# A change to a kernel

A Trainium2 kernel in Tile for eight cores. Each change is traced through the code before it is run; then its result is given, and at the end why.

## The inputs

From the reference program:

~~~python
kernel_name = 'mk_seq_postln_d1_jaxref_r4_e78b05'
~~~

The reference program's inputs, by name, type and shape, before any split over the cores:

~~~text
L0_attn_x: bfloat16 [2, 4096, 256]
L0_attn_w_q: bfloat16 [256, 256]
L0_attn_w_k: bfloat16 [256, 256]
L0_attn_w_v: bfloat16 [256, 256]
L0_attn_g_q: bfloat16 [16]
L0_attn_g_k: bfloat16 [16]
L0_attn_w_o: bfloat16 [256, 256]
L0_attn_b_o: bfloat16 [256]
L0_attn_gamma: bfloat16 [256]
L0_attn_beta: bfloat16 [256]
L0_ffn_w_gate: bfloat16 [704, 256]
L0_ffn_w_up: bfloat16 [704, 256]
L0_ffn_w_down: bfloat16 [256, 704]
~~~

## The kernel

This version passes the check below.

~~~python
import concourse.bass as bass
from concourse import mybir
from contextlib import ExitStack
F = mybir.dt.float32
B = mybir.dt.bfloat16
H = mybir.dt.float16
I32 = mybir.dt.int32
ACTF = mybir.ActivationFunctionType
ALU = mybir.AluOpType
AX = mybir.AxisListType
ET = mybir.EngineType
SHARP = 15.0
THR = 0.27
NT = 32
SLACK = 0.6
WARM = 0.62
DUTY = 1150.0
MAGIC = 1.5 * 2.0**22
CHUNKS = ((0, 512), (512, 256), (768, 128), (896, 128))
SEGS = ((0,), (1,), (2,), (3,), (4, 5), (6, 7))
class Sched:
    def __init__(self):
        self.now = 0.0
        self.free = dict(dve=0.0, pool=0.0, pe=0.0, act=0.0)
        self.pm = 0.0
        self.holder = None
        self.credit = 0.0
        self.tasks = []
        self.limit = dict(proj=2, quant=2)
    def add(self, gen, kind=None, gate=None):
        t = [gen, 0.0, None, kind, gate]
        t[2] = next(gen)
        self.tasks.append(t)
        return t
    def live(self):
        seen = {}
        for t in list(self.tasks):
            if t[4] and not t[4]():
                continue
            seen[t[3]] = seen.get(t[3], 0) + 1
            if seen[t[3]] <= self.limit.get(t[3], 1):
                yield t
    def blocked(self, t):
        return t[2][1] in (1, 2) and self.holder is not None
    def _issue(self, t):
        chain, flag = t[2]
        start = max(self.now, t[1])
        if flag in (1, 2):
            start = max(start, self.pm)
        for e, c in chain:
            if e == "pe":
                self.credit += c * 1100.0
                c *= WARM
            start = max(start, self.free[e]) + c
            self.free[e] = start
            start += 0.12
        if flag in (1, 3):
            self.pm = start
        if flag == 2:
            self.holder = t
        if flag == 3:
            self.holder = None
        t[1] = start
        try:
            t[2] = next(t[0])
        except StopIteration:
            self.tasks.remove(t)
            print('DBG done', t[0].__name__, round(self.now,1), round(t[1],1), flush=True)
    def step(self, dt, pe):
        self.free["pe"] = max(self.free["pe"], self.now) + pe
        n = 0
        progress = True
        while progress and n < 6:
            progress = False
            for t in self.live():
                if self.blocked(t):
                    continue
                chain, flag = t[2]
                first = chain[0][0] if chain else None
                ready = t[1]
                if flag in (1, 2):
                    ready = max(ready, self.pm)
                if first == "pe":
                    if ready > self.free["pe"] + 0.05:
                        continue
                    if self.free["pe"] + chain[0][1] * WARM > self.now + dt + SLACK:
                        continue
                    if any(self.free[e] > self.now + 1.6 for e, _ in chain[1:]):
                        continue
                elif first is not None:
                    if ready > max(self.now, self.free[first]) + 0.2 or self.free[first] > self.now + 1.2:
                        continue
                self._issue(t)
                n += 1
                progress = True
                break
        self.now += dt
    def force(self, t):
        print('DBG force', round(self.now,1), t[0].__name__, t[0].gi_frame.f_lineno, 'ready', round(t[1],1), t[2], {k:round(v,1) for k,v in self.free.items()}, flush=True)
        if self.blocked(t):
            t = self.holder
        self.now = max(self.now, t[1], self.pm if t[2][1] in (1, 2) else 0.0)
        self._issue(t)
    def drain(self, until=None):
        while self.tasks and (until is None or until in self.tasks):
            best = None
            for t in self.live():
                if self.blocked(t):
                    continue
                r = max(t[1], self.pm if t[2][1] in (1, 2) else 0.0, self.now)
                if best is None or r < best[0] - 1e-9:
                    best = (r, t)
            self.now = max(self.now, best[0])
            self._issue(best[1])
def input_shard_spec():
    return {"L0_attn_x": ("core_a", None, None)}
def kernel(tc, ins, outs):
    nc = tc.nc
    out = outs[0]
    V, S, G, T = nc.vector, nc.scalar, nc.gpsimd, nc.tensor
    with ExitStack() as es:
        cp = es.enter_context(tc.sbuf_pool(name="const", bufs=1))
        wk = es.enter_context(tc.sbuf_pool(name="work", bufs=2))
        mp = es.enter_context(tc.sbuf_pool(name="mod", bufs=5))
        psS = es.enter_context(tc.psum_pool(name="psS", bufs=2))
        psA = es.enter_context(tc.psum_pool(name="psA", bufs=1))
        psM = es.enter_context(tc.psum_pool(name="psM", bufs=1))
        es.enter_context(tc.manual_schedule(engines={ET.PE, ET.Activation, ET.DVE, ET.Pool, ET.SP}))
        xs = ins["L0_attn_x"][0, :, :]
        xb = cp.tile([128, NT, 256], B, name="xb", tag="big")
        xTh = [cp.tile([128, 2, 2048], B, name=f"xT{i}", tag=f"xT{i}") for i in range(2)]
        xo = cp.tile([128, 8, 256], B, name="xo")
        xoT = cp.tile([128, 2, 1024], B, name="xoT")
        wraw = cp.tile([128, 3, 2, 256], B, name="wraw")
        gam = cp.tile([128, 2], B, name="gam")
        bet = cp.tile([128, 2], B, name="bet")
        grow = cp.tile([128, 2, 16], B, name="grow")
        bo = cp.tile([128, 256], B, name="bo")
        wo = cp.tile([128, 4, 256], B, name="wo")
        pre = cp.tile([128, 1], F, name="pre")
        def load_xb(b, eng):
            rows = xs[512 * b : 512 * b + 512, :]
            eng.dma_start(out=xb[:, 4 * b : 4 * b + 4, :], in_=rows.rearrange("(t p) d -> p t d", p=128))
        def load_xT(b, eng):
            for k in range(2):
                o = 512 * (b % 4)
                eng.dma_start_transpose(out=xTh[b // 4][:, k, o : o + 512], in_=xs[512 * b : 512 * b + 512, 128 * k : 128 * k + 128])
        def xT(b):
            return xTh[b // 4][:, :, 512 * (b % 4) : 512 * (b % 4) + 512]
        def load_w(i, n, eng):
            eng.dma_start(out=wraw[:, i], in_=ins["L0_attn_w_" + n][:, :].rearrange("(k p) n -> p k n", p=128))
        def load_xo(q0, nq, eng):
            rows = xs[bass.ds((pid % 4) * 1024 + q0, nq), :]
            eng.dma_start(out=xo[:, q0 // 128 : (q0 + nq) // 128, :], in_=rows.rearrange("(t p) d -> p t d", p=128))
        def load_xoT(q0, nq, eng):
            for k in range(2):
                eng.dma_start_transpose(out=xoT[:, k, q0 : q0 + nq], in_=xs[bass.ds((pid % 4) * 1024 + q0, nq), 128 * k : 128 * k + 128])
        G.dma_start(out=gam[:], in_=ins["L0_attn_gamma"][:].rearrange("(k p) -> p k", p=128))
        G.dma_start(out=bet[:], in_=ins["L0_attn_beta"][:].rearrange("(k p) -> p k", p=128))
        load_xb(0, S)
        load_w(1, "k", S)
        load_xT(0, S)
        pid = nc.sync.partition_id()
        load_xo(*CHUNKS[0], nc.sync)
        load_w(0, "q", nc.sync)
        load_xoT(*CHUNKS[0], nc.sync)
        load_w(2, "v", nc.sync)
        for i, n in enumerate(("q", "k")):
            nc.sync.dma_start(out=grow[:, i, :], in_=ins["L0_attn_g_" + n][:].unsqueeze(0).to_broadcast((128, 16)))
        wkeep = wraw[:, 0].rearrange("p k n -> p (k n)")
        for b in range(1, 8):
            load_xb(b, nc.sync)
            load_xT(b, nc.sync)
        wov = ins["L0_attn_w_o"][:, :].rearrange("(b j e d) n -> j d b e n", b=2, j=4, e=2, d=16)
        for c in CHUNKS[1:]:
            load_xo(*c, nc.sync)
            load_xoT(*c, nc.sync)
        nc.sync.dma_start(out=bo[:], in_=ins["L0_attn_b_o"][:].unsqueeze(0).to_broadcast((128, 256)))
        idb = cp.tile([128, 128], B, name="idb")
        idh = cp.tile([128, 128], H, name="idh")
        idf = cp.tile([128, 128], F, name="idf")
        bm = cp.tile([128, 8], F, name="bm")
        mk = cp.tile([128, 2], F, name="mk")
        gamf = cp.tile([128, 2], F, name="gamf")
        wqk = cp.tile([128, 2, 2, 256], B, name="wqk")
        betb = cp.tile([128, 2, 128], B, name="betb")
        bias = cp.tile([128, 2, 256], B, name="bias")
        Gk = cp.tile([128, 8], H, name="Gk")
        Gq = cp.tile([128, 2, 4, 32], H, name="Gq")
        Vp = cp.tile([128, NT, 2, 144], B, name="Vp")
        V.memset(pre[:], 0.0)
        S.activation(pre[:], pre[:], ACTF.Sigmoid)
        G.memset(idf[:], 0.0)
        G.affine_select(out=idf[:], in_=idf[:], compare_op=ALU.not_equal, fill=1.0, base=0, pattern=[[-1, 128]], channel_multiplier=1)
        V.tensor_copy(idb[:], idf[:])
        V.tensor_copy(idh[:], idf[:])
        cb = cp.tile([128, 2, 256], F, name="cb", tag="fa")
        Cg = cp.tile([128, 2, 256], B, name="Cg")
        G.memset(cb[:], -1.0 / 256)
        for k in range(2):
            G.affine_select(out=cb[:, k, :], in_=cb[:, k, :], compare_op=ALU.not_equal, fill=255.0 / 256, base=128 * k, pattern=[[-1, 256]], channel_multiplier=1)
        G.tensor_copy(gamf[:], gam[:])
        for k in range(2):
            G.tensor_scalar(Cg[:, k, :], cb[:, k, :], gamf[:, k : k + 1], 0.0, ALU.mult, ALU.add)
        for k in range(2):
            G.tensor_copy(betb[:, k, :], bet[:, k : k + 1].to_broadcast((128, 128)))
        G.memset(bm[:], 1.0)
        G.affine_select(out=bm[:], in_=bm[:], compare_op=ALU.is_ge, fill=0.0, base=0, pattern=[[-16, 8]], channel_multiplier=1)
        G.affine_select(out=bm[:], in_=bm[:], compare_op=ALU.is_ge, fill=0.0, base=15, pattern=[[16, 8]], channel_multiplier=-1)
        def late_memsets():
            G.memset(Vp[:, :, :, 128:144], 0.0)
            G.memset(wo[:], 0.0)
            for j in range(4):
                for b in range(2):
                    nc.sync.dma_start(out=wo[32 * j : 32 * j + 16, 2 * b : 2 * b + 2, :], in_=wov[j, :, b])
        def consts2():
            m16 = cp.tile([128, 16], F, name="m16")
            gqf = cp.tile([128, 2], F, name="gqf")
            g1 = cp.tile([128, 2, 16], F, name="g1")
            gqm = cp.tile([128, 8], F, name="gqm")
            def pool_part():
                G.tensor_scalar(gqm[:], bm[:], gqf[:, 0:1], 0.0, ALU.mult, ALU.add)
                for e in range(2):
                    src = gqm[:].rearrange("p (j e) -> p j e", e=2)[:, :, e : e + 1]
                    G.tensor_copy(Gq[:, e], src.to_broadcast((128, 4, 32)))
            return [
                lambda: V.tensor_reduce(mk[:, 0:1], bm[:].rearrange("p (j e) -> p j e", e=2)[:, :, 0], axis=AX.X, op=ALU.add),
                lambda: V.tensor_reduce(mk[:, 1:2], bm[:].rearrange("p (j e) -> p j e", e=2)[:, :, 1], axis=AX.X, op=ALU.add),
                lambda: V.tensor_reduce(m16[:], idf[:].rearrange("p (h d) -> p d h", h=8), axis=AX.X, op=ALU.add),
                lambda: V.tensor_tensor(g1[:], grow[:], m16[:].unsqueeze(1).to_broadcast((128, 2, 16)), ALU.mult),
                lambda: V.tensor_reduce(gqf[:], g1[:], axis=AX.X, op=ALU.add),
                lambda: V.tensor_scalar(Gk[:], bm[:], gqf[:, 1:2], None, ALU.mult),
                pool_part,
            ]
        kT = cp.tile([128, 2, 4096], H, name="kT")
        qm = cp.tile([128, 2, 2, 1024], H, name="qm")
        gq = cp.tile([128, 4, 1024], B, name="gq")
        wgT = cp.tile([128, 2, 2, 704], B, name="wgT")
        wdT = cp.tile([128, 6, 256], B, name="wdT")
        late = {}
        def rsqrt_ops(dst, src, n, tag):
            t1 = wk.tile([128, n], F, name="rs1", tag="rs1" + tag)
            t2 = wk.tile([128, n], F, name="rs2", tag="rs2" + tag)
            ops = [
                lambda: V.tensor_scalar(t1[:].bitcast(I32), src.bitcast(I32), 1, None, ALU.logical_shift_right),
                lambda: V.tensor_scalar(t1[:].bitcast(I32), t1[:].bitcast(I32), -1.0, float(0x5F1FFFF9), ALU.mult, ALU.add),
            ]
            for it, (c0, c1) in enumerate(((-0.703952253, 1.68191391), (-0.5, 1.5))):
                ops += [
                    lambda: V.tensor_tensor(t2[:], t1[:], t1[:], ALU.mult),
                    lambda c0=c0: V.scalar_tensor_tensor(t2[:], t2[:], c0, src, ALU.mult, ALU.mult),
                    lambda c1=c1, it=it: V.scalar_tensor_tensor(dst if it == 1 else t1[:], t2[:], c1, t1[:], ALU.add, ALU.mult),
                ]
            return ops
        def rsqrt(*a):
            for op in rsqrt_ops(*a):
                op()
        def sigma_ops(mv, n, tag, sig, fl):
            ve = wk.tile([128, n], F, name="ve", tag="ve" + tag)
            rs = wk.tile([128, n], F, name="rstd", tag="rstd" + tag)
            return (
                [lambda: V.tensor_scalar(ve[:], mv[:, :, 1], 1e-5, None, ALU.add)]
                + rsqrt_ops(rs[:], ve[:], n, "ln" + tag)
                + [lambda: V.tensor_tensor(sig, ve[:], rs[:], ALU.mult), lambda: V.tensor_scalar(fl, ve[:], 1e-24, None, ALU.mult)]
            )
        def ln_stats(src, n, tag):
            st = wk.tile([128, n, 6], F, name="st", tag="st" + tag)
            mv = wk.tile([128, n, 2], F, name="mv", tag="mv" + tag)
            for i in range(n):
                V.bn_stats(st[:, i, :], src[i])
            for i in range(n):
                V.bn_aggr(mv[:, i, :], st[:, i, :])
            return mv
        def ln_rstd(mv, n, tag):
            ve = wk.tile([128, n], F, name="ve", tag="ve" + tag)
            V.tensor_scalar(ve[:], mv[:, :, 1], 1e-5, None, ALU.add)
            rs = wk.tile([128, n], F, name="rstd", tag="rstd" + tag)
            rsqrt(rs[:], ve[:], n, "ln" + tag)
            return rs
        def quant(dst, src, ng):
            n = ng * 16
            am = wk.tile([128, ng], F, name="am", tag="am")
            sc = wk.tile([128, ng], F, name="scl", tag="scl")
            inv = wk.tile([128, ng], F, name="inv", tag="inv")
            a = wk.tile([128, n], F, name="qa", tag="qa")
            p = wk.tile([128, n], F, name="qp", tag="qp")
            g3 = lambda ap: ap.rearrange("p (g k) -> p g k", k=16)
            u = n / 960.0
            yield [("dve", 2 * u + 0.4 + ng * 0.0084)], 0
            V.tensor_reduce(am[:], g3(src), axis=AX.X, op=ALU.max, apply_absolute_value=True)
            V.tensor_scalar(sc[:], am[:], (1.0 + 2.0**-22) / 6.0, 1e-12, ALU.mult, ALU.max)
            V.reciprocal(inv[:], sc[:])
            V.tensor_tensor(g3(a[:]), g3(src), inv[:].unsqueeze(2).to_broadcast((128, ng, 16)), ALU.mult)
            yield [("dve", 2 * u + 0.3)], 0
            V.tensor_scalar(p[:].bitcast(I32), a[:].bitcast(I32), 0x7F800000, None, ALU.bitwise_and)
            V.tensor_scalar(p[:], p[:], 1.0, MAGIC, ALU.max, ALU.mult)
            V.tensor_tensor(a[:], a[:], p[:], ALU.add)
            yield [("dve", 2 * u + 0.2)], 0
            V.tensor_tensor(a[:], a[:], p[:], ALU.subtract)
            V.tensor_tensor(g3(dst), g3(a[:]), sc[:].unsqueeze(2).to_broadcast((128, ng, 16)), ALU.mult)
        done = set()
        c2 = lambda ap: ap.rearrange("p a t c -> p (a t c)")
        hd = lambda ap: ap.rearrange("p a t (h d) -> p (a t h) d", d=16)
        def sigma(sf, src, nt):
            yield [("dve", 0.45 * nt)], 0
            mv = ln_stats([src[:, i, :] for i in range(nt)], nt, "p")
            yield [("dve", 2.0)], 0
            for op in sigma_ops(mv, nt, "p", sf[:, 0, :nt], sf[:, 1, :nt]):
                op()
        def norm2(kh, parts, nt):
            kb = wk.tile([128, 2, nt, 128], F, name="kb", tag="kb")
            h = (nt + 1) // 2
            for pi, (xT, sf, w, b) in enumerate(parts):
                cs = slice(128 * b, 128 * b + 128)
                for lo, hi in ((0, h), (h, nt)) if nt > 1 else ((0, 1),):
                    fin = hi == nt
                    yield [("pe", 0.214 * (hi - lo) + 0.05)] + ([("dve", 0.05 + 0.2 * nt)] if fin else []), (3 if nt > 1 else 1) if fin else 2
                    if lo == 0:
                        pk = psM.tile([128, 4, 128], F, name="pk", tag="pm")
                    for i in range(lo, hi):
                        for k in range(2):
                            T.matmul(pk[:, i, :], lhsT=xT[:, k, 128 * i : 128 * i + 128], rhs=wqk[:, w, k, cs], start=(k == 0), stop=(k == 1))
                for i in range(nt):
                    V.scalar_tensor_tensor(kb[:, pi, i, :], bias[:, w, cs], sf[:, 0, i : i + 1], pk[:, i, :], ALU.mult, ALU.add)
            sq = wk.tile([128, 2, nt, 128], F, name="sq", tag="sq", bufs=1)
            yield [("pool", 0.2 + 0.56 * nt)], 0
            G.tensor_tensor(c2(sq[:]), c2(kb[:]), c2(kb[:]), ALU.mult)
            yield from unit(kh, kb, sq, [p[1] for p in parts], nt)
        def unit(kh, kb, sq, sfs, nt):
            n2 = wk.tile([128, 64], F, name="n2", tag="n2")
            rn = wk.tile([128, 64], F, name="rn", tag="rn")
            nh = 16 * nt
            yield [("dve", 0.1 + 0.27 * nt)], 0
            V.tensor_reduce(n2[:, :nh], hd(sq[:]), axis=AX.X, op=ALU.add)
            yield [("dve", 1.9)], 0
            norm_floor(n2, sfs, nt)
            rsqrt(rn[:, :nh], n2[:, :nh], nh, "n")
            yield [("pool", 0.2 + 0.56 * nt)], 0
            G.tensor_tensor(hd(kh[:]), hd(kb[:]), rn[:, :nh].unsqueeze(2).to_broadcast((128, nh, 16)), ALU.mult)
        def norm_floor(n2, sfs, nt):
            for pi, sf in enumerate(sfs):
                v = n2[:, 8 * nt * pi : 8 * nt * pi + 8 * nt].rearrange("p (t h) -> p t h", h=8)
                V.tensor_tensor(v, v, sf[:, 1, :nt].unsqueeze(2).to_broadcast((128, nt, 8)), ALU.max)
        def put(kh, pi, nt, is_q, tok0, b):
            n = 128 * nt
            yield [("pe", 0.107 * nt + 0.05), ("dve", (0.25 + 0.28 * nt) if is_q else (0.12 + 0.07 * nt))], 1
            pt = psM.tile([128, 512], H, name="pt", tag="pm")
            for i in range(nt):
                T.transpose(pt[:, 128 * i : 128 * i + 128], kh[:, pi, i, :], idh[:])
            if is_q:
                for e in range(2):
                    V.tensor_scalar(qm[:, b, e, tok0 : tok0 + n], pt[:, :n], mk[:, e : e + 1], None, ALU.mult)
                done.add(("q", tok0, b))
            else:
                V.tensor_copy(kT[:, b, tok0 : tok0 + n], pt[:, :n])
        def vpart(xT, b, t0):
            nt = 4
            cs = slice(128 * b, 128 * b + 128)
            yield [("pe", 0.2), ("act", 0.2), ("dve", 0.1)], 1
            pg = psM.tile([128, 4, 8], F, name="pg", tag="pm")
            for i in range(nt):
                T.matmul(pg[:, i, :], lhsT=kT[:, b, 128 * (t0 + i) : 128 * (t0 + i) + 128], rhs=Gk[:], start=True, stop=True)
            gk = wk.tile([128, 4, 8], F, name="gk", tag="gk")
            S.activation(gk[:], pg[:], ACTF.Sigmoid)
            V.tensor_scalar(gk[:], gk[:], 0.75, 0.25, ALU.mult, ALU.add)
            for lo, hi in ((0, 2), (2, 4)):
                yield [("pe", 0.48)] + ([("dve", 0.68)] if lo else []), 3 if lo else 2
                if lo == 0:
                    pv = psM.tile([128, 4, 128], F, name="pv", tag="pm")
                for i in range(lo, hi):
                    for k in range(2):
                        T.matmul(pv[:, i, :], lhsT=xT[:, k, 128 * i : 128 * i + 128], rhs=wraw[:, 2, k, cs], start=(k == 0), stop=(k == 1))
            vmul(t0, b, pv, gk)
        def vmul(t0, b, pv, gk):
            V.tensor_tensor(
                Vp[:, t0 : t0 + 4, b, 0:128].rearrange("p t (h d) -> p t h d", d=16),
                pv[:].rearrange("p t (h d) -> p t h d", d=16),
                gk[:].unsqueeze(3).to_broadcast((128, 4, 8, 16)),
                ALU.mult,
            )
            done.add((t0 // 4, b))
        def projk(blk):
            src = xb[:, 4 * blk : 4 * blk + 4, :]
            sf = wk.tile([128, 2, 4], F, name="sf", tag="sf")
            yield from sigma(sf, src, 4)
            kh = wk.tile([128, 2, 4, 128], H, name="kh", tag="kh")
            yield from norm2(kh, [(xT(blk), sf, 1, 0), (xT(blk), sf, 1, 1)], 4)
            for b in range(2):
                yield from put(kh, b, 4, False, 512 * blk, b)
                yield from vpart(xT(blk), b, 4 * blk)
        def projq(q0, nq):
            nt = nq // 128
            sf = wk.tile([128, 2, 4], F, name="sf", tag="sf")
            yield from sigma(sf, xo[:, q0 // 128 : q0 // 128 + nt, :], nt)
            kh = wk.tile([128, 2, nt, 128], H, name="kh", tag="kh")
            x_ = xoT[:, :, q0 : q0 + nq]
            yield from norm2(kh, [(x_, sf, 0, 0), (x_, sf, 0, 1)], nt)
            for b in range(2):
                yield from put(kh, b, nt, True, q0, b)
            yield from gateq(q0, nq)
        def second(xTs, sfs, kb, sq):
            kh = wk.tile([128, 2, 4, 128], H, name="kh", tag="kh")
            yield from unit(kh, kb, sq, sfs, 4)
            yield from put(kh, 0, 4, False, 0, 1)
            yield from put(kh, 1, 4, True, 0, 1)
            yield from vpart(xTs[0], 1, 0)
        def gateq(q0, nq):
            for b in range(2):
                for e in range(2):
                    yield [("pe", 0.45), ("act", 0.5), ("dve", 0.4)], 1
                    pg = psM.tile([128, 512], F, name="pgq", tag="pm")
                    T.matmul(pg[:, :nq], lhsT=Gq[:, e].rearrange("p j d -> p (j d)"), rhs=qm[:, b, e, q0 : q0 + nq], start=True, stop=True)
                    sg = wk.tile([128, 512], F, name="sg", tag="sg", bufs=1)
                    S.activation(sg[:, :nq], pg[:, :nq], ACTF.Sigmoid)
                    V.tensor_scalar(gq[:, 2 * b + e, q0 : q0 + nq], sg[:, :nq], 0.75, 0.25, ALU.mult, ALU.add)
            done.add(("gq", q0))
        def startup():
            A = psS.tile([128, 3, 512], F, name="ps", tag="ps")
            Bt = psS.tile([128, 3, 512], F, name="ps", tag="ps")
            pm = psM.tile([128, 512], F, name="pm", tag="pm")
            pv = psA.tile([128, 4, 128], F, name="acc", tag="acc")
            src = [xb[:, 0:4, :], xo[:, 0:4, :]]
            xTs = [xT(0), xoT[:, :, 0:512]]
            sfs = [wk.tile([128, 2, 4], F, name="sf", tag="sf") for _ in range(2)]
            for a in range(2):
                pw = (A, Bt)[a][:, 2, :].rearrange("p (k n) -> p k n", k=2)
                for ko in range(2):
                    for k in range(2):
                        T.matmul(pw[:, ko, :], lhsT=Cg[:, k, 128 * ko : 128 * ko + 128], rhs=wraw[:, 1 - a, k, :], start=(k == 0), stop=(k == 1))
                S.activation(wqk[:, 1 - a], pw, ACTF.Copy)
            for i in (1, 0):
                for k in range(2):
                    T.matmul(pm[:, 256 * i : 256 * i + 256], lhsT=betb[:, k, :], rhs=wraw[:, i, k, :], start=(k == 0), stop=(k == 1))
            S.activation(bias[:], pm[:].rearrange("p (i n) -> p i n", i=2), ACTF.Copy)
            mvk = ln_stats([src[0][:, i, :] for i in range(4)], 4, "s")
            st = wk.tile([128, 4, 6], F, name="st", tag="stq")
            mvq = wk.tile([128, 4, 2], F, name="mv", tag="mvq")
            ok = sigma_ops(mvk, 4, "s", sfs[0][:, 0], sfs[0][:, 1])
            oq = sigma_ops(mvq, 4, "p", sfs[1][:, 0], sfs[1][:, 1])
            other = [lambda i=i: V.bn_stats(st[:, i, :], src[1][:, i, :]) for i in range(4)]
            other += [lambda i=i: V.bn_aggr(mvq[:, i, :], st[:, i, :]) for i in range(4)]
            while ok or other:
                if ok:
                    ok.pop(0)()
                if other:
                    other.pop(0)()
            diag = wk.tile([128, 8, 128], B, name="diag", tag="h")
            for i in range(4):
                G.tensor_scalar(diag[:, i, :], idb[:], sfs[0][:, 0, i : i + 1], 0.0, ALU.mult, ALU.add)
            c2ops = consts2()
            for op in oq:
                op()
                if c2ops:
                    c2ops.pop(0)()
            for i in range(4):
                G.tensor_scalar(diag[:, 4 + i, :], idb[:], sfs[1][:, 0, i : i + 1], 0.0, ALU.mult, ALU.add)
            for op in c2ops:
                op()
            late_memsets()
            sq = wk.tile([128, 2, 4, 128], F, name="sq", tag="sq", bufs=1)
            kh = wk.tile([128, 2, 4, 128], H, name="kh", tag="kh")
            n2 = wk.tile([128, 64], F, name="n2", tag="n2")
            rn = wk.tile([128, 64], F, name="rn", tag="rn")
            nops = []
            for a in range(2):
                w = 1 - a
                pk = A[:, a, :].rearrange("p (t c) -> p t c", c=128)
                for i in range(4):
                    for k in range(2):
                        T.matmul(pk[:, i, :], lhsT=xTs[a][:, k, 128 * i : 128 * i + 128], rhs=wqk[:, w, k, 0:128], start=(i == 0 and k == 0), stop=False)
                for i in range(4):
                    T.matmul(pk[:, i, :], lhsT=diag[:, 4 * a + i, :], rhs=bias[:, w, 0:128], start=False, stop=(i == 3))
                S.activation(sq[:, a], pk, ACTF.Square)
                cs = slice(32 * a, 32 * a + 32)
                nops.append(
                    [
                        lambda a=a, cs=cs: V.tensor_reduce(n2[:, cs], sq[:, a].rearrange("p t (h d) -> p (t h) d", d=16), axis=AX.X, op=ALU.add),
                        lambda a=a, cs=cs: norm_floor(n2[:, cs], [sfs[a]], 4),
                    ]
                    + rsqrt_ops(rn[:, cs], n2[:, cs], 32, f"n{a}")
                    + [
                        lambda a=a, cs=cs: V.tensor_tensor(
                            kh[:, a].rearrange("p t (h d) -> p (t h) d", d=16),
                            A[:, a, :].rearrange("p (h d) -> p h d", d=16),
                            rn[:, cs].unsqueeze(2).to_broadcast((128, 32, 16)),
                            ALU.mult,
                        )
                    ]
                )
            for op in nops[0][:7]:
                op()
            nops[0] = nops[0][7:]
            while nops[0] or nops[1]:
                for o in nops:
                    if o:
                        o.pop(0)()
            kb2 = wk.tile([128, 2, 4, 128], F, name="kb", tag="kb")
            sq2 = wk.tile([128, 2, 4, 128], F, name="kb", tag="kb")
            for a in range(2):
                w = 1 - a
                pk = Bt[:, a, :].rearrange("p (t c) -> p t c", c=128)
                for i in range(4):
                    for k in range(2):
                        T.matmul(pk[:, i, :], lhsT=xTs[a][:, k, 128 * i : 128 * i + 128], rhs=wqk[:, w, k, 128:256], start=(i == 0 and k == 0), stop=False)
                for i in range(4):
                    T.matmul(pk[:, i, :], lhsT=diag[:, 4 * a + i, :], rhs=bias[:, w, 128:256], start=False, stop=(i == 3))
                S.activation(sq2[:, a], pk, ACTF.Square)
                S.activation(kb2[:, a], pk, ACTF.Copy)
            for i in range(4):
                for k in range(2):
                    T.matmul(pv[:, i, :], lhsT=xTs[0][:, k, 128 * i : 128 * i + 128], rhs=wraw[:, 2, k, 0:128], start=(k == 0), stop=(k == 1))
            for a in range(2):
                pt = (A, Bt)[a][:, 2, :].bitcast(H)
                for i in range(4):
                    T.transpose(pt[:, 128 * i : 128 * i + 128], kh[:, a, i, :], idh[:])
                if a == 0:
                    S.activation(kT[:, 0, 0:512], pt[:, 0:512], ACTF.Copy)
                else:
                    V.tensor_scalar(qm[:, 0, 0, 0:512], pt[:, 0:512], mk[:, 0:1], None, ALU.mult)
                    V.tensor_scalar(qm[:, 0, 1, 0:512], pt[:, 0:512], mk[:, 1:2], None, ALU.mult)
            pg = psM.tile([128, 4, 8], F, name="pg", tag="pm")
            for i in range(4):
                T.matmul(pg[:, i, :], lhsT=kT[:, 0, 128 * i : 128 * i + 128], rhs=Gk[:], start=True, stop=True)
            gk = wk.tile([128, 4, 8], F, name="gk", tag="gk")
            S.activation(gk[:], pg[:], ACTF.Sigmoid)
            V.tensor_scalar(gk[:], gk[:], 0.75, 0.25, ALU.mult, ALU.add)
            vmul(0, 0, pv, gk)
            done.add(("q", 0, 0))
            return xTs, sfs, kb2, sq2
        def weight_prep():
            yield [], 0
            wgr = cp.tile([128, 2, 6, 256], B, name="wgr", tag="xT0")
            G.memset(wgr[64:128, :, 5, :], 0.0)
            for i, n in enumerate(("gate", "up")):
                w = ins["L0_ffn_w_" + n]
                nc.sync.dma_start(out=wgr[:, i, 0:5, :], in_=w[0:640, :].rearrange("(t p) d -> p t d", p=128))
                nc.sync.dma_start(out=wgr[0:64, i, 5, :], in_=w[640:704, :])
            wgq = cp.tile([128, 2, 6, 256], B, name="wgq", tag="s6")
            for i in range(2):
                for t in range(0, 6, 2):
                    yield from quant(wgq[:, i, t : t + 2, :].rearrange("p t d -> p (t d)"), wgr[:, i, t : t + 2, :].rearrange("p t d -> p (t d)"), 32)
                for k in range(2):
                    yield [("pe", 0.7), ("dve", 0.6)], 1
                    pw = psM.tile([128, 768], B, name="pw", tag="pm")
                    for t in range(6):
                        T.transpose(pw[:, 128 * t : 128 * t + 128], wgq[:, i, t, 128 * k : 128 * k + 128], idb[:])
                    V.tensor_copy(wgT[:, i, k, :], pw[:, 0:704])
            done.add("wg")
        def weight_prep2():
            yield [], 0
            wd2 = cp.tile([128, 2, 2, 704], B, name="wd2", tag="xT1")
            wdr, wdq = wd2[:, 0], wd2[:, 1]
            nc.sync.dma_start(out=wdr, in_=ins["L0_ffn_w_down"][:, :].rearrange("(t p) d -> p t d", p=128))
            for t in range(2):
                yield from quant(wdq[:, t, 0:352], wdr[:, t, 0:352], 22)
                yield from quant(wdq[:, t, 352:704], wdr[:, t, 352:704], 22)
            for t in range(2):
                yield [("pe", 0.7), ("dve", 0.8)], 1
                pw = psM.tile([128, 6, 128], B, name="pw2", tag="pm")
                for i in range(6):
                    r = 128 if i < 5 else 64
                    T.transpose(pw[0:r, i, :], wdq[:, t, 128 * i : 128 * i + r], idb[:])
                V.tensor_copy(wdT[:, 0:5, 128 * t : 128 * t + 128], pw[:, 0:5, :])
                V.tensor_copy(wdT[0:64, 5, 128 * t : 128 * t + 128], pw[0:64, 5, :])
            done.add("wd")
        def ffn_tile(fz, q0, ti, yo, yi):
            for lo in (0, 2):
                yield [("pe", 0.48)] + ([("dve", 0.95)] if lo else []), 3 if lo else 2
                if lo == 0:
                    po = psM.tile([128, 256], F, name="po", tag="pm")
                for g in (lo, lo + 1):
                    T.matmul(po[:], lhsT=fz[:, g, 128 * ti : 128 * ti + 128], rhs=wo[:, g, :], start=(g == 0), stop=(g == 3))
            y = wk.tile([128, 256], F, name="y", tag="y")
            V.tensor_tensor(y[:], po[:], late["xr"][:, q0 // 128 + ti, :], ALU.add)
            mv = ln_stats([y[:]], 1, "a")
            yield [("dve", 1.8)], 0
            rs = ln_rstd(mv, 1, "a")
            x1 = wk.tile([128, 256], F, name="x1", tag="x1")
            V.tensor_scalar(x1[:], y[:], mv[:, 0, 0:1], rs[:, 0:1], ALU.subtract, ALU.mult)
            xq = wk.tile([128, 256], B, name="xq", tag="xq")
            yield from quant(xq[:], x1[:], 16)
            yield [("pe", 0.25), ("dve", 0.3)], 1
            px = psM.tile([128, 2, 128], B, name="pxq", tag="pm")
            for k in range(2):
                T.transpose(px[:, k, :], xq[:, 128 * k : 128 * k + 128], idb[:])
            xqT = wk.tile([128, 2, 128], B, name="xqT", tag="xqT")
            V.tensor_copy(xqT[:], px[:])
            h = wk.tile([128, 704], F, name="h", tag="h")
            for hf in range(2):
                fs = slice(352 * hf, 352 * hf + 352)
                yield [("pe", 0.6), ("act", 0.4), ("dve", 0.5)], 1
                pgt = psM.tile([128, 352], F, name="pgt", tag="pm")
                for k in range(2):
                    T.matmul(pgt[:], lhsT=xqT[:, k, :], rhs=wgT[:, 0, k, fs], start=(k == 0), stop=(k == 1))
                sg = wk.tile([128, 352], F, name="sgf", tag="sgf")
                S.activation(sg[:], pgt[:], ACTF.Sigmoid)
                V.tensor_tensor(sg[:], pgt[:], sg[:], ALU.mult)
                yield [("pe", 0.6), ("dve", 0.5)], 1
                put_ = psM.tile([128, 352], F, name="put", tag="pm")
                for k in range(2):
                    T.matmul(put_[:], lhsT=xqT[:, k, :], rhs=wgT[:, 1, k, fs], start=(k == 0), stop=(k == 1))
                V.tensor_tensor(h[:, fs], put_[:], sg[:], ALU.mult)
            hq = wk.tile([128, 704], B, name="hq", tag="hq")
            for hf in range(2):
                fs = slice(352 * hf, 352 * hf + 352)
                yield from quant(hq[:, fs], h[:, fs], 22)
            yield [("pe", 0.7), ("dve", 0.8)], 1
            ph = psM.tile([128, 6, 128], B, name="ph", tag="pm")
            for i in range(6):
                r = 128 if i < 5 else 64
                T.transpose(ph[0:r, i, :], hq[:, 128 * i : 128 * i + r], idb[:])
            hT = wk.tile([128, 6, 128], B, name="hT", tag="hT")
            V.tensor_copy(hT[:, 0:5, :], ph[:, 0:5, :])
            V.tensor_copy(hT[0:64, 5, :], ph[0:64, 5, :])
            for lo in (0, 2, 4):
                yield [("pe", 0.48)] + ([("dve", 0.95)] if lo == 4 else []), {0: 2, 2: 0, 4: 3}[lo]
                if lo == 0:
                    pd = psM.tile([128, 256], F, name="pd", tag="pm")
                for i in (lo, lo + 1):
                    r = 128 if i < 5 else 64
                    T.matmul(pd[:], lhsT=hT[0:r, i, :], rhs=wdT[0:r, i, :], start=(i == 0), stop=(i == 5))
            y2 = wk.tile([128, 256], F, name="y2", tag="y2")
            V.tensor_tensor(y2[:], pd[:], x1[:], ALU.add)
            mv = ln_stats([y2[:]], 1, "b")
            yield [("dve", 1.8)], 0
            rs = ln_rstd(mv, 1, "b")
            V.tensor_scalar(yo[:, yi, :], y2[:], mv[:, 0, 0:1], rs[:, 0:1], ALU.subtract, ALU.mult)
            late[q0] -= 1
            if late[q0] == 0:
                send(yo, q0, late["nt", q0])
        ov = out[:, :, :].rearrange("b (s n) d -> (b s) n d", s=4)
        def make_xr():
            xr = late["xr"] = cp.tile([128, 8, 256], F, name="xr", tag="fa")
            for i in range(8):
                yield [("pool", 0.65)], 0
                G.tensor_tensor(xr[:, i, :], xo[:, i, :], bo[:], ALU.add)
        def send(yo, q0, nt):
            every = cp.tile([128, 8, nt * 256], B, name=f"ev{q0}", tag="big")
            with tc.collective(replica_groups=[list(range(8))], shared_outs=[every[:]], sems=1) as cc:
                (recv,) = cc.sems
                cc.remote_dma_broadcast_einops(every[:], yo[:].rearrange("p t d -> p (t d)"), remote_sem=recv, repeat="R p f -> S p R f")
                cc.wait_inc(recv, 16, acquire=[every[:]])
            for r in range(8):
                nc.sync.dma_start(
                    out=ov[r, q0 : q0 + 128 * nt, :].rearrange("(t p) d -> p t d", p=128),
                    in_=every[:, r, :].rearrange("p (t d) -> p t d", d=256),
                )
        def post(fz, q0, nq):
            nt = nq // 128
            if q0 == 0:
                sc.add(make_xr(), "quant")
            yo = cp.tile([128, nt, 256], B, name=f"yo{q0}")
            late[q0] = late["nt", q0] = nt
            for ti in range(nt):
                sc.add(ffn_tile(fz, q0, ti, yo, ti), "quant", lambda: "wg" in done and "wd" in done)
        sc = Sched()
        first = startup()
        need = {}
        t2 = sc.add(second(*first), "proj")
        need[(0, 1)] = need[("q", 0, 1)] = t2
        for b in range(1, 8):
            need[(b, 0)] = need[(b, 1)] = sc.add(projk(b), "proj")
        sc.add(gateq(*CHUNKS[0]), "gate")
        for q0, nq in CHUNKS[1:]:
            need[("q", q0, 0)] = need[("q", q0, 1)] = need[("gq", q0)] = sc.add(projq(q0, nq), "proj")
        sc.add(weight_prep(), "wprep", lambda: all((b, 1) in done for b in range(4)))
        sc.add(weight_prep2(), "wprep", lambda: all((b, 1) in done for b in range(8)))
        quads = []
        state = dict(i=0, ready=0.0, acc=None)
        def require(key):
            while key not in done and key in need:
                assert need[key] in sc.tasks, key
                sc.force(need[key])
        def value_quad():
            q = quads[0]
            if q["last"] > state["i"] - 2 and not q.get("flush"):
                return False
            if q["first"]:
                if state["ready"] > sc.now and not q.get("flush"):
                    return False
                state["acc"] = psA.tile([128, 512], F, name="acc", tag="acc")
            acc = state["acc"]
            quads.pop(0)
            nq, b, e, ts = q["nq"], q["g"] // 2, q["g"] % 2, q["ts"]
            for u, t in enumerate(ts):
                for j in range(4):
                    m, sl = q["m"][j]
                    T.matmul(acc[32 * j : 32 * j + 32, :nq], lhsT=Vp[:, t, b, 32 * j + 16 * e : 32 * j + 16 * e + 32], rhs=m[:, sl, nq * u : nq * u + nq], start=(q["first"] and u == 0), stop=(q["end"] and u == len(ts) - 1))
            if q["end"]:
                q["evac"](acc)
                sc.free["dve"] = max(sc.free["dve"], sc.now + 1.2) + 0.65
                state["ready"] = sc.free["dve"] + 0.2
            return True
        def run(units, w):
            for q, j in units:
                require(("q", q["q0"], q["g"] // 2))
                for t in q["ts"]:
                    require((t // 4, q["g"] // 2))
            nu = len(units)
            ps = psS.tile([128, 3, 512], F, name="ps", tag="ps")
            dum = 0
            while sc.credit < 0 and dum < 2:
                T.matmul(ps[:, 0, :], lhsT=idb[:], rhs=wkeep, start=True, stop=True)
                dum += 1
                sc.credit += 512
            for u in range(len(units[0][0]["ts"])):
                for sl, (q, j) in enumerate(units):
                    nq, q0, b, e, t = q["nq"], q["q0"], q["g"] // 2, q["g"] % 2, q["ts"][u]
                    T.matmul(ps[:, sl, nq * u : nq * u + nq], lhsT=kT[32 * j : 32 * j + 32, b, 128 * t : 128 * t + 128], rhs=qm[32 * j : 32 * j + 32, b, e, q0 : q0 + nq], start=True, stop=True)
            m = mp.tile([128, 3, 512], B, name="m", tag="m")
            S.activation(m[:, :nu, :w], ps[:, :nu, :w], ACTF.Sigmoid, bias=-2.0 * SHARP * THR, scale=2.0 * SHARP)
            for sl, (q, j) in enumerate(units):
                q["m"].append((m, sl))
                q["last"] = state["i"]
                if j == 3:
                    quads.append(q)
            pe = 0.06 + w / 1950.0 + 0.265 * dum
            sc.credit += nu * w / 4
            for _ in range(2):
                if quads and value_quad():
                    pe += 0.06 + w / 1950.0
                    sc.credit += w
                else:
                    break
            state["i"] += 1
            dt = 0.052 + nu * w / 1200.0
            sc.credit = min(sc.credit - DUTY * dt, 700.0)
            sc.step(dt, pe)
        for ci, (q0, nq) in enumerate(CHUNKS):
            fz = cp.tile([128, 4, nq], B, name=f"fz{q0}", tag=f"fz{ci}")
            per = 512 // nq if nq <= 256 else 1
            if ci == 0:
                fa = cp.tile([128, 4, 512], F, name="fa", tag="fa")
                parts = [[4 * b + i for b in bl for i in range(4)] for bl in SEGS]
            else:
                parts = [list(range(NT))]
            def evac(acc, g, first, final, ci=ci, q0=q0, nq=nq, fz=fz):
                if ci == 0:
                    if first:
                        V.tensor_copy(fa[:, g, :], acc[:])
                    else:
                        V.tensor_tensor(fa[:, g, :], acc[:], fa[:, g, :], ALU.add)
                    if final:
                        require(("gq", q0))
                        G.tensor_tensor(fz[:, g, :], fa[:, g, :], gq[:, g, q0 : q0 + nq], ALU.mult)
                else:
                    require(("gq", q0))
                    V.tensor_tensor(fz[:, g, :], acc[:, :nq], gq[:, g, q0 : q0 + nq], ALU.mult)
                if final and g == 3:
                    post(fz, q0, nq)
            units = []
            for pi, tl in enumerate(parts):
                for g in range(4):
                    for s0 in range(0, len(tl), per):
                        q = dict(q0=q0, nq=nq, g=g, ts=tl[s0 : s0 + per], m=[], first=s0 == 0, end=s0 + per >= len(tl))
                        q["evac"] = lambda acc, g=g, f=pi == 0, l=pi == len(parts) - 1, ev=evac: ev(acc, g, f, l)
                        for j in range(4):
                            units.append((q, j))
                            if len(units) == 3:
                                run(units, nq * per)
                                units = []
            if units:
                run(units, nq * per)
        print('DBG stream end', sc.now, [(t[3], t[0].__name__, round(t[1],1)) for t in sc.tasks], flush=True)
        while quads:
            quads[0]["flush"] = True
            value_quad()
        sc.drain()
~~~

## The check

Each version is built for the chip and then run in the instruction-level simulator with its race detector on. The run must end, and the outputs must be finite and agree with the reference within bounds. A version can fail by a data race, a semaphore race, a deadlock, NaN or inf, wrong values, a read of memory that it has not written, or a refusal by the build. The simulator fills memory that was never written with NaN and refuses most reads of bytes that still belong to an earlier tile. Tile gives a tile its slot at its first write; tiles of one tag take their slots in the order in which the code first writes them, while other ready work may be reordered; a deadlock over slots is found when the kernel is built. The race detector takes semaphore waits and drains, with what follows from them, as order. Queue order serves between TensorE's matmuls and transposes, except in the row-tile case below; on another engine it does not order a compute instruction's write after an earlier compute instruction's read, whatever the distance. It also counts as data races, when nothing orders them, two engines on one PSUM bank and 32-partition quadrant, reads included; two matmuls from different row tiles of one tiling mode into one bank and quadrant; and two Pool instructions in which different Q7 cores both read or both write the same 16 partitions, the cores being counted from each operand's start partition. A wait on an engine's compute instruction covers its earlier compute instructions. Most reads of SBUF or PSUM bytes last written under another tensor's name are refused, padding included.

## Change 1, to the kernel above

~~~diff
--- before.py
+++ after.py
@@ -68,33 +68,37 @@
             print('DBG done', t[0].__name__, round(self.now,1), round(t[1],1), flush=True)
     def step(self, dt, pe):
         self.free["pe"] = max(self.free["pe"], self.now) + pe
+        self._fill(dt, False, 0.9)
+        self._fill(dt, True, 0.0)
+        self._fill(dt, False, 1.5)
+        self.now += dt
+    def _fill(self, dt, pe, look):
         n = 0
         progress = True
         while progress and n < 6:
             progress = False
             for t in self.live():
-                if self.blocked(t):
-                    continue
                 chain, flag = t[2]
                 first = chain[0][0] if chain else None
+                if self.blocked(t) or (first == "pe") != pe:
+                    continue
                 ready = t[1]
                 if flag in (1, 2):
                     ready = max(ready, self.pm)
-                if first == "pe":
+                if pe:
                     if ready > self.free["pe"] + 0.05:
                         continue
                     if self.free["pe"] + chain[0][1] * WARM > self.now + dt + SLACK:
                         continue
-                    if any(self.free[e] > self.now + 1.6 for e, _ in chain[1:]):
+                    if any(self.free[e] > self.now + 2.0 for e, _ in chain[1:]):
                         continue
                 elif first is not None:
-                    if ready > max(self.now, self.free[first]) + 0.2 or self.free[first] > self.now + 1.2:
+                    if ready > max(self.now, self.free[first]) + 0.2 or self.free[first] > self.now + look:
                         continue
                 self._issue(t)
                 n += 1
                 progress = True
                 break
-        self.now += dt
     def force(self, t):
         print('DBG force', round(self.now,1), t[0].__name__, t[0].gi_frame.f_lineno, 'ready', round(t[1],1), t[2], {k:round(v,1) for k,v in self.free.items()}, flush=True)
         if self.blocked(t):
@@ -660,7 +664,7 @@
         need[(0, 1)] = need[("q", 0, 1)] = t2
         for b in range(1, 8):
             need[(b, 0)] = need[(b, 1)] = sc.add(projk(b), "proj")
-        sc.add(gateq(*CHUNKS[0]), "gate")
+        sc.add(gateq(*CHUNKS[0]), "gate", lambda: ("q", 0, 1) in done)
         for q0, nq in CHUNKS[1:]:
             need[("q", q0, 0)] = need[("q", q0, 1)] = need[("gq", q0)] = sc.add(projq(q0, nq), "proj")
         sc.add(weight_prep(), "wprep", lambda: all((b, 1) in done for b in range(4)))
~~~

### Trace

1. The hunks in order.
 - `step` now charges `free["pe"]`, calls `_fill` three times (non-PE work with look 0.9, PE work, non-PE work with look 1.5), then advances `now`.
 - `_fill` holds the old loop, with the filter `(first == "pe") != pe`, the chain bound 2.0 instead of 1.6, and `look` instead of 1.2.
 - The first `gateq` gets the gate `("q", 0, 1) in done`.
 - No tile, shape, bank or semaphore is named. What changes is the program order of the generators' stages. That reaches tags `sf`, `kb`, `sq`, `kh`, `n2`, `pm`, `acc`, `m` and the tiles `qm` and `gq`.

2. Python legality. In `step`, `pe` is a number; in `_fill` it is a Boolean. With `pe` true, `first == "pe"` holds, so `chain[0][1]` exists. The empty chains of `weight_prep` give `first = None`, which passes only the non-PE calls and skips both conditions, so they still issue. `live()` iterates over a list copy and the loop breaks after each issue. Nothing fails here.

3. Does the gate keep `gq` from being written in time? `require(("gq", 0))` does nothing, because `need` has that key only for `CHUNKS[1:]`. So the four stages must be issued before the last segment of chunk 0 ends. `second` is the first `proj` task and is forced by `require(("q", 0, 1))` when g reaches 2, about 32 units or 11 runs in, after which `("q", 0, 1)` is in `done`. Chunk 0 has 32*4*4 = 512 units, or 171 runs of 0.052 + 1536/1200 = 1.33 us, about 227 us. Each stage needs 0.45*0.62 = 0.28 us of PE and a free `pm`. Eight projections use `pm` for roughly 8 us each, so room remains. The final `fz` multiply starts only with segment (6, 7).

4. Does the gate alter reads of `qm`? `gateq` reads `qm[:, 1, e, 0:512]` at b=1, and that is written in `put(kh, 1, 4, True, 0, 1)`, which adds the `done` key just after both writes. The gate therefore puts the writes ahead of the reads in program order, whatever `_fill` does. `add` calls `next(gen)`, which reaches only the first yield. In `drain` the gate is already open.

5. Can two tasks hold `pm` (one buffer) at once? Each flag-1 stage writes and evacuates in one stage. Flag 2 sets `holder`, and `blocked` refuses flags 1 and 2 until flag 3. `_fill` still tests `self.blocked(t)` in the same condition. Non-PE stages all carry flag 0, so passing them first or last does not touch the bank.

6. Slots of `sf` at the start: two are live from `startup` until `norm_floor` in `second`, and `projk(1)` writes a third in its second stage. If that came first on VectorE, it would wait on a later instruction of its own queue. First trip: now = 0, free dve = 0. The look-0.9 pass issues `second` stage 1 (0.1 + 1.08 = 1.18), giving free = 1.18 and ready 1.30. Then 1.18 > 0.9 stops VectorE work. In the look-1.5 pass `second` is first in the list, 1.30 <= 1.38 and 1.18 <= 1.5, so `norm_floor` is issued. Only afterwards does `projk(1)` get a turn. The narrower first look does not reverse the order.

7. Slots of `kb`: `sq2` and `kb2` fill both. `sq2` is written first and its last reader, the reduce, is in that same stage 1. `projk(1)` takes that slot. `projk(2)` becomes live only when `second` is removed, by the limit of 2. `kh`, `n2`, `rn`, `gk`, `mv` have two buffers for two live tasks, so order among them cannot close a cycle. The `quant` tags have two users at most, since `ffn_tile` is gated on both weight preparations.

8. `sq` has one buffer for two projections. Suppose `projk(2)`'s Pool square is issued before `projk(1)`'s reduce: Pool then waits for a later VectorE instruction, which itself needs only an earlier Pool one. A cycle would need `projk(2)`'s reduce ahead of `projk(1)`'s on VectorE. Its ready time is about 2.44 us later, and the earlier listed task is eligible whenever it is, so this does not occur. With the roles reversed (the later task overtakes), a cycle would need `projk(1)`'s reduce ahead of `projk(2)`'s on VectorE. That reversed case is not excluded in general, but no printed line produces it.

9. Tag `m` has five buffers, and value quads may be held back by `state["ready"]`, which depends on `free["dve"]`. Does the wider look starve them? Worst free after a step: start <= now + 1.7, plus 2.0 gives 3.7, or 2.37 after `now` advances by 1.33. At the evacuation, ready = 2.37 + 0.65 + 0.2 = 3.22 past `now`. The next first quad passes three runs later (3.99). The old bound, 1.2 + 0.2 + 2.0 - 1.33 + 0.85 = 2.92, also needs three runs.
 - Evacuation in run k reads a quad with `last` <= k-2, so the next group may use m of run k-2, read in run k+3.
 - The activation of run k+3 needs that slot. It waits for the value matmul issued after the scores of run k+3, which themselves need `ps` from run k+1. No cycle: the stall would close if the scores of run k+5 came first.
 - PE chains allowed up to 2.0 end near now + 3.4, below the same bound.

10. Other reuses. `wgr` on tag `xT0` and `wd2` on `xT1` are gated by `done` keys added with the last reads. `xr` on `fa` is written after `post`, behind the last `fa` read. `every` on `big` comes after all projections. These gates are untouched. Cross-engine waits are Tile's, drawn from the accesses in program order, so a new interleaving gets its own. The row-tile score matmuls still use a bank per `sl`.

11. Weighing. The arithmetic on the data is unchanged, so wrong values have no source, and reads of `qm` are better guarded than before. The riskiest access is the reuse of the single `sq` slot and of `m` under the altered order. List order in `live()` closes the ordinary `sq` case and the 3.22 us bound closes `m`. A slot deadlock through an overtaking projection is the only residue, and it is not shown by the lines. The forecast is a pass.

Verdict before the run: it passes the check (chance of passing: 83 in 100).

### Result

The version passed the check.

## Why change 1 passed

A near version read memory that it had not written, or went out of bounds:

~~~text
concourse.bass_interp.WorkerFailure: Worker process crashed during simulation: 1 (exit code 1), 2 (exit code 1), 3 (exit code 1), 4 (exit code 1), 5 (exit code 1), 6 (exit code 1), 7 (exit code 1), 8 (exit code 1)
Worker 1 raised RuntimeError: Attempt to read data for sbuf tensor qm_210 (id: 33) accessed memory that's uninitialized
(The other workers' errors are in this exception's `raised`, and on stderr.)
~~~

From that version to this one:

~~~diff
--- before.py
+++ after.py
@@ -665,5 +665,5 @@
         for b in range(1, 8):
             need[(b, 0)] = need[(b, 1)] = sc.add(projk(b), "proj")
-        sc.add(gateq(*CHUNKS[0]), "gate")
+        sc.add(gateq(*CHUNKS[0]), "gate", lambda: ("q", 0, 1) in done)
         for q0, nq in CHUNKS[1:]:
             need[("q", q0, 0)] = need[("q", q0, 1)] = need[("gq", q0)] = sc.add(projq(q0, nq), "proj")
~~~

The place most easily broken is the first `gateq`. Its b=1 stages read `qm[:, b, e, q0 : q0 + nq]`, and for tokens 0 to 511 those bytes are written only by `put(kh, 1, 4, True, 0, 1)` inside `second`, a separate task. `startup` writes only the b=0 half. Tile draws its dependencies from the accesses in program order, so a read traced ahead of its first write gets no wait for it.

The two tasks have different kinds, "proj" and "gate", so `live()` offers both. The new `_fill(dt, True, 0.0)` takes PE-led stages in a pass of their own and, within it, the first that fits. Nothing but timing estimates kept `gateq` behind `second`.

The near version has the new `_fill` but adds the task bare, `sc.add(gateq(*CHUNKS[0]), "gate")`. Its run stopped on "sbuf tensor qm_210", uninitialized. The message names no instruction, but the one line that differs concerns `gateq` alone, and its b=1 matmuls are its only reads of `qm` that `startup` has not already written, so they were the reader. The gate `lambda: ("q", 0, 1) in done` hides the task until `put` has traced both `V.tensor_scalar` writes and added the key. The rule is the check's: a matmul's read of unwritten memory fails. The order comes from the code.

On a chip. No chip run of this version is shown, and a pass in the simulator leaves that open.

The trace in hindsight. The forecast was right, and step 4 decided it: it ties the gate to the `done` key added after both `qm` writes. It did not say that without the gate the new passes let `gateq` overtake.

Step 9 is right that the `m` stall closes if the scores of run k+5 precede the reader, since those scores need the `ps` slot of run k+3. Its 3.22 us, which step 11 calls a bound, is not one: it leaves out `force`, which issues stages with no look test before the value quads of the same run and can push `free["dve"]` further.

Step 11 weighed the `sq` and `m` slots as the riskiest; the near version shows that the access which the new `_fill` breaks is the `qm` read, and the gate closes it.

Step 8 left a reversed `sq` order open, and step 9 estimated timing; the pass settles that neither deadlocks in this build.

To carry over. When a change reorders a hand-written scheduler's tasks, check for each task that reads another task's tile whether a gate, rather than a time estimate, keeps its read after the first write in program order.
